# Reordering the first mixture-of-experts stage: the shared expert runs first and ungated, with new loading order, semaphore offsets and PSUM placement for the routing results

A Trainium2 kernel in raw Bass, reviewed for correctness before it was run.

## The reference

~~~python
import numpy as np
import jax
import jax.numpy as jnp
def _softmax(x, axis=-1):
    return jax.nn.softmax(x, axis=axis)
def _gelu(x):
    return jax.nn.gelu(x, approximate=True)
def _silu(x):
    return jax.nn.silu(x)
def _sigmoid(x):
    return jax.nn.sigmoid(x)
def _layernorm(x, axis=-1, eps=1e-05):
    m = jnp.mean(x, axis=axis, keepdims=True)
    v = jnp.var(x, axis=axis, keepdims=True)
    return (x - m) / jnp.sqrt(v + eps)
def _scatter_add(tgt, idx, src, axis=0):
    return tgt.at[idx].add(src)
def _segment_sum(src, seg, n):
    return jax.ops.segment_sum(src, seg, n)
kernel_name = 'mk_adaln_d2_jaxref_r8_a22627'
def setup_inputs(seed: int=0):
    np.random.seed(seed)
    _w = jnp.asarray
    def _L0_attn_setup():
        import jax, jax.numpy as jnp
        import numpy as np
        import math
        CTX_LEN = 96
        N_EMBD = 128
        def _depthwise_causal_conv(z, w, T, C):
            return jax.lax.conv_general_dilated(z, w, window_strides=(1,), padding=[(T - 1, 0)], feature_group_count=C, dimension_numbers=('NCH', 'OIH', 'NCH'))
        key = jax.random.key(seed)
        ks = jax.random.split(key, 8)
        B, T, C = (8, CTX_LEN, N_EMBD)
        x = jax.random.normal(ks[0], (B, T, C), dtype=jnp.float32)
        time_decay = jax.random.normal(ks[1], (C, 1), dtype=jnp.float32) * 0.1
        time_first = jnp.full((C, 1), math.log(0.3), dtype=jnp.float32)
        time_mix = jax.random.uniform(ks[2], (1, 1, C), dtype=jnp.float32)
        s = 0.02
        Wk = jax.random.normal(ks[3], (C, C), dtype=jnp.float32) * s
        Wv = jax.random.normal(ks[4], (C, C), dtype=jnp.float32) * s
        Wr = jax.random.normal(ks[5], (C, C), dtype=jnp.float32) * s
        Wo = jax.random.normal(ks[6], (C, C), dtype=jnp.float32) * s
        return {'x': x, 'time_decay': time_decay, 'time_first': time_first, 'time_mix': time_mix, 'Wk': Wk, 'Wv': Wv, 'Wr': Wr, 'Wo': Wo}
    _L0_attn_in = _L0_attn_setup()
    def _L0_ffn_setup():
        import jax, jax.numpy as jnp
        import numpy as np
        D_EMBED = 128
        D_FF = 512
        N_EXPERTS = 8
        TOP_K = 2
        N_SHARED = 1
        B, S = (2, 256)
        key = jax.random.key(seed)
        ks = jax.random.split(key, 12)
        sd = 1.0 / np.sqrt(D_EMBED)
        sf = 1.0 / np.sqrt(D_FF)
        return {'x': jax.random.normal(ks[0], (B, S, D_EMBED), dtype=jnp.float32), 'Wg': jax.random.normal(ks[1], (D_EMBED, N_EXPERTS), dtype=jnp.float32) * sd, 'bg': jnp.zeros((N_EXPERTS,), dtype=jnp.float32), 'W1': jax.random.normal(ks[2], (N_EXPERTS, D_EMBED, D_FF), dtype=jnp.float32) * sd, 'b1': jnp.zeros((N_EXPERTS, D_FF), dtype=jnp.float32), 'W2': jax.random.normal(ks[3], (N_EXPERTS, D_FF, D_EMBED), dtype=jnp.float32) * sf, 'b2': jnp.zeros((N_EXPERTS, D_EMBED), dtype=jnp.float32), 'Ws1': jax.random.normal(ks[4], (N_SHARED, D_EMBED, D_FF), dtype=jnp.float32) * sd, 'bs1': jnp.zeros((N_SHARED, D_FF), dtype=jnp.float32), 'Ws2': jax.random.normal(ks[5], (N_SHARED, D_FF, D_EMBED), dtype=jnp.float32) * sf, 'bs2': jnp.zeros((N_SHARED, D_EMBED), dtype=jnp.float32)}
    _L0_ffn_in = _L0_ffn_setup()
    _L0_c = _w((lambda *s: np.random.randn(*s).astype(np.float32) * 0.05)(1, 128))
    _L0_wmod = _w((lambda *s: np.random.randn(*s).astype(np.float32) * 0.05)(128, 6 * 128) * 128 ** (-0.5))
    def _L1_attn_setup():
        import jax, jax.numpy as jnp
        import numpy as np
        B, S, D, H = (2, 256, 128, 16)
        DK = D // H
        key = jax.random.key(seed)
        ks = jax.random.split(key, 7)
        s = 1.0 / np.sqrt(D)
        return {'x': jax.random.normal(ks[0], (B, S, D), dtype=jnp.float32), 'Wq': jax.random.uniform(ks[1], (D, D), jnp.float32, -s, s), 'bq': jax.random.uniform(ks[2], (D,), jnp.float32, -s, s), 'Wk': jax.random.uniform(ks[3], (D, D), jnp.float32, -s, s), 'bk': jax.random.uniform(ks[4], (D,), jnp.float32, -s, s), 'Wv': jax.random.uniform(ks[5], (D, D), jnp.float32, -s, s), 'bv': jax.random.uniform(ks[6], (D,), jnp.float32, -s, s)}
    _L1_attn_in = _L1_attn_setup()
    def _L1_ffn_setup():
        import jax, jax.numpy as jnp
        import numpy as np
        E = 8
        K = 2
        CF = 1.25
        key = jax.random.key(seed)
        kx, kr, kg, ku, kd = jax.random.split(key, 5)
        D, F = (128, 512)
        x = jax.random.normal(kx, (4, 256, D), dtype=jnp.float32)
        router_w = 0.02 * jax.random.normal(kr, (E, D), dtype=jnp.float32)
        wg = jax.random.normal(kg, (E, D, F), dtype=jnp.float32) / np.sqrt(D)
        wu = jax.random.normal(ku, (E, D, F), dtype=jnp.float32) / np.sqrt(D)
        wd = jax.random.normal(kd, (E, F, D), dtype=jnp.float32) / np.sqrt(F)
        return {'x': x, 'router_w': router_w, 'wg': wg, 'wu': wu, 'wd': wd}
    _L1_ffn_in = _L1_ffn_setup()
    _L1_c = _w((lambda *s: np.random.randn(*s).astype(np.float32) * 0.05)(1, 128))
    _L1_wmod = _w((lambda *s: np.random.randn(*s).astype(np.float32) * 0.05)(128, 6 * 128) * 128 ** (-0.5))
    _d = {'L0_attn_x': _L0_attn_in['x'], 'L0_attn_time_decay': _L0_attn_in['time_decay'], 'L0_attn_time_first': _L0_attn_in['time_first'], 'L0_attn_time_mix': _L0_attn_in['time_mix'], 'L0_attn_Wk': _L0_attn_in['Wk'], 'L0_attn_Wv': _L0_attn_in['Wv'], 'L0_attn_Wr': _L0_attn_in['Wr'], 'L0_attn_Wo': _L0_attn_in['Wo'], 'L0_ffn_Wg': _L0_ffn_in['Wg'], 'L0_ffn_bg': _L0_ffn_in['bg'], 'L0_ffn_W1': _L0_ffn_in['W1'], 'L0_ffn_b1': _L0_ffn_in['b1'], 'L0_ffn_W2': _L0_ffn_in['W2'], 'L0_ffn_b2': _L0_ffn_in['b2'], 'L0_ffn_Ws1': _L0_ffn_in['Ws1'], 'L0_ffn_bs1': _L0_ffn_in['bs1'], 'L0_ffn_Ws2': _L0_ffn_in['Ws2'], 'L0_ffn_bs2': _L0_ffn_in['bs2'], 'L0_c': _L0_c, 'L0_wmod': _L0_wmod, 'L1_attn_Wq': _L1_attn_in['Wq'], 'L1_attn_bq': _L1_attn_in['bq'], 'L1_attn_Wk': _L1_attn_in['Wk'], 'L1_attn_bk': _L1_attn_in['bk'], 'L1_attn_Wv': _L1_attn_in['Wv'], 'L1_attn_bv': _L1_attn_in['bv'], 'L1_ffn_router_w': _L1_ffn_in['router_w'], 'L1_ffn_wg': _L1_ffn_in['wg'], 'L1_ffn_wu': _L1_ffn_in['wu'], 'L1_ffn_wd': _L1_ffn_in['wd'], 'L1_c': _L1_c, 'L1_wmod': _L1_wmod}
    _x0 = _d['L0_attn_x']
    _d['L0_attn_x'] = jax.random.normal(jax.random.fold_in(jax.random.key(seed), 1), (1, 2048, 128), dtype=_x0.dtype)
    del _x0
    return _d
def reference(L0_attn_x, L0_attn_time_decay, L0_attn_time_first, L0_attn_time_mix, L0_attn_Wk, L0_attn_Wv, L0_attn_Wr, L0_attn_Wo, L0_ffn_Wg, L0_ffn_bg, L0_ffn_W1, L0_ffn_b1, L0_ffn_W2, L0_ffn_b2, L0_ffn_Ws1, L0_ffn_bs1, L0_ffn_Ws2, L0_ffn_bs2, L0_c, L0_wmod, L1_attn_Wq, L1_attn_bq, L1_attn_Wk, L1_attn_bk, L1_attn_Wv, L1_attn_bv, L1_ffn_router_w, L1_ffn_wg, L1_ffn_wu, L1_ffn_wd, L1_c, L1_wmod):
    def _L0_attn_ref(x, time_decay, time_first, time_mix, Wk, Wv, Wr, Wo):
        import jax, jax.numpy as jnp
        import numpy as np
        import math
        CTX_LEN = 96
        N_EMBD = 128
        def _depthwise_causal_conv(z, w, T, C):
            return jax.lax.conv_general_dilated(z, w, window_strides=(1,), padding=[(T - 1, 0)], feature_group_count=C, dimension_numbers=('NCH', 'OIH', 'NCH'))
        B, T, C = x.shape
        xs = jnp.pad(x, ((0, 0), (1, 0), (0, 0)))[:, :-1]
        xm = x * time_mix + xs * (1.0 - time_mix)
        k = jnp.einsum('btc,dc->bdt', xm, Wk)
        v = jnp.einsum('btc,dc->bdt', xm, Wv)
        r = jnp.einsum('btc,dc->btd', xm, Wr)
        k = jnp.exp(jnp.minimum(k, 60.0))
        kv = k * v
        time_curve = (jnp.arange(T - 1, dtype=jnp.float32) - (T - 2))[None, :]
        time_w = jnp.concatenate([jnp.exp(time_decay) * time_curve, time_first], axis=-1)
        w = jnp.exp(time_w)[:, None, :]
        wkv = _depthwise_causal_conv(kv, w, T, C)
        wk = _depthwise_causal_conv(k, w, T, C) + 1e-09
        rwkv = jax.nn.sigmoid(r) * jnp.swapaxes(wkv / wk, 1, 2)
        return jnp.einsum('btc,dc->btd', rwkv, Wo)
    def _L0_ffn_ref(x, Wg, bg, W1, b1, W2, b2, Ws1, bs1, Ws2, bs2):
        import jax, jax.numpy as jnp
        import numpy as np
        D_EMBED = 128
        D_FF = 512
        N_EXPERTS = 8
        TOP_K = 2
        N_SHARED = 1
        B, S = (2, 256)
        Bsz, Ssz, D = x.shape
        T = Bsz * Ssz
        xf = x.reshape(T, D)
        logits = xf @ Wg + bg
        probs = jax.nn.softmax(logits, axis=-1)
        scores, indices = jax.lax.top_k(probs, TOP_K)
        E = W1.shape[0]
        gate = jnp.zeros((T, E), dtype=x.dtype).at[jnp.arange(T)[:, None], indices].add(scores)
        y = jnp.zeros_like(xf)
        for e in range(E):
            h = jax.nn.gelu(xf @ W1[e] + b1[e], approximate=False)
            out = h @ W2[e] + b2[e]
            y = y + out * gate[:, e:e + 1]
        ns = Ws1.shape[0]
        shared = jnp.zeros_like(xf)
        for s in range(ns):
            shared = shared + (jax.nn.gelu(xf @ Ws1[s] + bs1[s], approximate=False) @ Ws2[s] + bs2[s])
        y = y + shared / ns
        return y.reshape(Bsz, Ssz, D)
    def _L1_attn_ref(x, Wq, bq, Wk, bk, Wv, bv):
        import jax, jax.numpy as jnp
        import numpy as np
        B, S, D, H = (2, 256, 128, 16)
        DK = D // H
        b, s, d = x.shape
        def proj(W, bias):
            return (jnp.einsum('bsd,ed->bse', x, W) + bias).reshape(b, s, H, DK).transpose(0, 2, 1, 3)
        q, k, v = (proj(Wq, bq), proj(Wk, bk), proj(Wv, bv))
        scores = jnp.einsum('bhqd,bhkd->bhqk', q, k) / np.sqrt(DK).astype(np.float32)
        causal = jnp.tril(jnp.ones((s, s), dtype=bool))
        scores = jnp.where(causal[None, None], scores, jnp.float32(-1000000000.0))
        attn = jax.nn.softmax(scores, axis=-1)
        out = jnp.einsum('bhqk,bhkd->bhqd', attn, v)
        return out.transpose(0, 2, 1, 3).reshape(b, s, d)
    def _L1_ffn_ref(x, router_w, wg, wu, wd):
        import jax, jax.numpy as jnp
        import numpy as np
        E = 8
        K = 2
        CF = 1.25
        B, L, D = x.shape
        xf = x.reshape(-1, D)
        N = xf.shape[0]
        capacity = max(1, int(CF * N / E))
        logits = xf @ router_w.T
        probs = jax.nn.softmax(logits, axis=-1)
        topw, topi = jax.lax.top_k(probs, K)
        topw = topw / (topw.sum(-1, keepdims=True) + 1e-06)
        fe = topi.reshape(-1)
        fw = topw.reshape(-1)
        ft = jnp.repeat(jnp.arange(N), K)
        order = jnp.lexsort((-fw, fe))
        se, sw, st = (fe[order], fw[order], ft[order])
        counts = jax.ops.segment_sum(jnp.ones_like(se), se, num_segments=E)
        starts = jnp.cumsum(counts) - counts
        rank = jnp.arange(N * K) - starts[se]
        keep = rank < capacity
        pos = jnp.where(keep, rank, capacity)
        disp = jnp.zeros((E, capacity + 1, D), x.dtype).at[se, pos].set(xf[st])
        disp = disp[:, :capacity]
        g = jnp.einsum('ecd,edf->ecf', disp, wg)
        u = jnp.einsum('ecd,edf->ecf', disp, wu)
        eo = jnp.einsum('ecf,efd->ecd', jax.nn.silu(g) * u, wd)
        gathered = eo[se, jnp.minimum(pos, capacity - 1)]
        contrib = gathered * (sw * keep.astype(x.dtype))[:, None]
        out = jnp.zeros_like(xf).at[st].add(contrib)
        return out.reshape(B, L, D)
    x = L0_attn_x
    mod = (_silu(L0_c) @ L0_wmod).reshape(L0_c.shape[0], 6, 1, -1)
    sa, ca, ga, sb, cb, gb = (mod[:, 0], mod[:, 1], mod[:, 2], mod[:, 3], mod[:, 4], mod[:, 5])
    ga = (2 * (ga >= 0) - 1) * jnp.maximum(jnp.abs(ga), 0.25)
    gb = (2 * (gb >= 0) - 1) * jnp.maximum(jnp.abs(gb), 0.25)
    h = _layernorm(x, axis=-1) * (1 + ca) + sa
    x = x + ga * _L0_attn_ref(h, L0_attn_time_decay, L0_attn_time_first, L0_attn_time_mix, L0_attn_Wk, L0_attn_Wv, L0_attn_Wr, L0_attn_Wo)
    h = _layernorm(x, axis=-1) * (1 + cb) + sb
    x = x + gb * _L0_ffn_ref(h, L0_ffn_Wg, L0_ffn_bg, L0_ffn_W1, L0_ffn_b1, L0_ffn_W2, L0_ffn_b2, L0_ffn_Ws1, L0_ffn_bs1, L0_ffn_Ws2, L0_ffn_bs2)
    mod = (_silu(L1_c) @ L1_wmod).reshape(L1_c.shape[0], 6, 1, -1)
    sa, ca, ga, sb, cb, gb = (mod[:, 0], mod[:, 1], mod[:, 2], mod[:, 3], mod[:, 4], mod[:, 5])
    ga = (2 * (ga >= 0) - 1) * jnp.maximum(jnp.abs(ga), 0.25)
    gb = (2 * (gb >= 0) - 1) * jnp.maximum(jnp.abs(gb), 0.25)
    h = _layernorm(x, axis=-1) * (1 + ca) + sa
    x = x + ga * _L1_attn_ref(h, L1_attn_Wq, L1_attn_bq, L1_attn_Wk, L1_attn_bk, L1_attn_Wv, L1_attn_bv)
    h = _layernorm(x, axis=-1) * (1 + cb) + sb
    x = x + gb * _L1_ffn_ref(h, L1_ffn_router_w, L1_ffn_wg, L1_ffn_wu, L1_ffn_wd)
    return x
_drawn_inputs = setup_inputs
def setup_inputs(seed=0):
    import zlib
    import numpy as np
    out = dict(_drawn_inputs(seed))
    spreads = {'L0_attn_time_first': (-1.2039728164672852, 0.6),
     'L0_ffn_bg': (0.0, 2.0),
     'L0_ffn_b1': (0.0, 2.0),
     'L0_ffn_b2': (0.0, 2.0),
     'L0_ffn_bs1': (0.0, 1.52),
     'L0_ffn_bs2': (0.0, 1.034)}
    factors = {'L0_attn_time_decay': 8.0,
     'L0_attn_time_mix': 8.0,
     'L0_attn_Wk': 8.0,
     'L0_attn_Wv': 8.0,
     'L0_attn_Wr': 8.0,
     'L0_attn_Wo': 8.0,
     'L1_attn_Wq': 6.384,
     'L1_attn_bq': 8.0,
     'L1_attn_Wk': 7.167,
     'L1_attn_bk': 64.0,
     'L1_attn_Wv': 3.282,
     'L1_attn_bv': 14.387}
    for name, (base, spread) in spreads.items():
        noise = np.random.default_rng([zlib.crc32(name.encode()), seed]).standard_normal(out[name].shape)
        drawn = base * np.exp(spread * noise) if base else spread * noise
        out[name] = jnp.asarray(drawn.astype(out[name].dtype))
    for name, factor in factors.items():
        out[name] = (out[name] * factor).astype(out[name].dtype)
    return out
~~~

## The kernel before

This version passed the check below.

Parts that the change does not touch are left out, as marked.

~~~python
from contextlib import ExitStack, contextmanager
import concourse.bass as bass
from concourse import mybir
F32 = mybir.dt.float32
BF16 = mybir.dt.bfloat16
I32 = mybir.dt.int32
ALU = mybir.AluOpType
ACT = mybir.ActivationFunctionType
AX = mybir.AxisListType
D = 128
NT = 2048
TB = 512
NB = NT // TB
NTILE = NT // 128
E = 8
F = 512
FC = F // 128
H = 16
DK = D // H
CAP = int(1.25 * NT / E)
LN_EPS = 1e-5
BIG = 3.0e38
STAGE = 6
QUAD = 4
NQ = H // QUAD
NBITS = 30
ROUND_BITS = 3
ROUNDS = NBITS // ROUND_BITS
NCAND = 2 ** ROUND_BITS - 1
ST = -(-CAP // 128)
NO_SLOT = 2 * E * ST * 128
ROW = D + 2
TD, TF, TM, C0, C1, BQ, BK = range(7)
SA, CA, GA, SB, CB, GB = range(6)
# ... lines 35 to 38 left out
def ln_tensor(pe, S, k, mean_ps, var_ps):
    def mean(b):
        pe.wait_ge(S.x_ready, 4 * k + b + 1)
        if b >= 2:
            pe.wait_ge(S.ln_centered, 4 * k + b - 1)
        pe.matmul(mean_ps[b % 2][:, :], S.mean_w[:, :], S.xT[:, blk(b)], start=True, stop=True).then_inc(S.ln_mean, 1)
    def variance(b):
        pe.wait_ge(S.ln_squared, 4 * k + b + 1)
        if b >= 2:
            pe.wait_ge(S.h_ready, 4 * k + b - 1)
        for u in range(4):
            last = pe.matmul(var_ps[b % 2][:, u:u + 1], S.sq[:, b % 2, blk(u, 128)], S.mean_w[:, 0:1], start=True, stop=True)
        last.then_inc(S.ln_var, 1)
    def spread(b):
        pe.wait_ge(S.ln_inverse, 4 * k + b + 1)
        for u in range(4):
            last = pe.matmul(var_ps[b % 2][:, blk(u, 128)], S.inv_sd[:, 4 * b + u:4 * b + u + 1].to_broadcast([128, 128]),
                             S.ident, start=True, stop=True)
        last.then_inc(S.ln_spread, 1)
    if k == 0:
# ... lines 59 to 68 left out
def ln_scalar(act, S, k, var_ps):
    def root(b):
        act.wait_ge(S.ln_var, 4 * k + b + 1)
        act.activation(S.inv_sd[:, blk(b, 4)], var_ps[b % 2][:, 0:4], ACT.Sqrt, bias=S.eps_col[:, :]).then_inc(S.ln_sd, 1)
    for b in range(NB):
        act.wait_ge(S.ln_centered, 4 * k + b + 1)
# ... lines 75 to 110 left out
def stage_mix(nc, S, A):
    with ExitStack() as ctx:
        sb = lambda n, s, d=F32: ctx.enter_context(nc.sbuf_tensor(n, s, d))
        ps = lambda n: ctx.enter_context(nc.psum_tensor(n, [128, TB], F32))
# ... lines 115 to 134 left out
        sem = S.sem
        w_in, c_exped, silu_done, mod_mm = sem("w_in"), sem("c_exped"), sem("silu_done"), sem("mod_mm")
        coef, xm_ready, kvr_ready, kmin_done = sem("coef"), sem("xm_ready"), sem("kvr_ready"), sem("kmin_done")
        kr_exped, kvr_read, rwkv_ready, o_ready = sem("kr_exped"), sem("kvr_read"), sem("rwkv_ready"), sem("o_ready")
# ... lines 139 to 141 left out
        def _(sp):
            sp.dma_start(S.cols[:, :], A["cols"]).then_inc(S.cols_in, 16)
            for b in range(NB):
                sp.dma_start(S.xT[:, blk(b)], A["xT"][:, blk(b)]).then_inc(S.x_in[b], 16)
            sp.dma_start(wmod[:, :, :], A["wmod"]).then_inc(w_in, 16)
            sp.dma_start(S.consts[:, :], A["consts"]).then_inc(S.const_in, 16)
            sp.dma_start(S.bits[:, :], A["bits"]).then_inc(S.const_in, 16)
            sp.dma_start(wmix[:, :, :], A["wmix"]).then_inc(w_in, 16)
            sp.dma_start(A["slots"].bitcast(I32).rearrange("(e r) w -> r e w", e=E),
                         A["empty_slots"].unsqueeze(1).to_broadcast([ST * 128, E, ROW])).then_inc(S.dram_init, 16)
# ... lines 152 to 154 left out
        def _(pe):
            pe.wait_ge(w_in, 32)
            pe.wait_ge(silu_done, 1)
            for layer in range(2):
                for j in range(6):
                    last = pe.matmul(o_ps[:, 6 * layer + j:6 * layer + j + 1], wmod[:, layer, blk(j, 128)],
                                     silu_c[:, layer:layer + 1], start=True, stop=True)
            last.then_inc(mod_mm, 1)
            ln_tensor(pe, S, 0, mean_ps, var_ps)
            for b in range(NB + 1):
                if b < NB:
# ... lines 166 to 168 left out
                    for j, bank in enumerate((k_ps, v_ps, r_ps)):
                        pe.matmul(bank[:, :], wmix[:, j, :], xm[:, b % 2, :], start=True, stop=True).then_inc(kvr_ready, 1)
                if b >= 1:
                    pe.wait_ge(rwkv_ready, b)
                    if b >= 2:
                        pe.wait_ge(S.x_ready, NB + b - 1)
                    pe.matmul(o_ps[:, :], wmix[:, 3, :], rwkv[:, (b - 1) % 2, :], start=True, stop=True).then_inc(o_ready, 1)
        @block.scalar
        def _(act):
# ... lines 178 to 193 left out
        def _(dve):
# ... lines 195 to 259 left out
            dve.wait_ge(S.x_ready, 2 * NB)
def router_tensor(pe, S, logits_ps, router_w, h_done, done):
    for t in range(NTILE):
        pe.wait_ge(S.h_ready, h_done + t // (NTILE // NB) + 1)
        last = pe.matmul(logits_ps[:, blk(t, E)], h_tile(S, t), router_w, start=True, stop=True)
    last.then_inc(done, 1)
def top2_vector(dve, S, link, R, to_exp, exped):
# ... lines 267 to 271 left out
    link(dve.tensor_reduce(R.m[:, :], R.p[:, :, :], AX.X, ALU.add))
    link(dve.reciprocal(R.m[:, :], R.m[:, :]))
    link(dve.tensor_tensor(R.p[:, :, :], R.p[:, :, :], wide(R.m[:, :]), ALU.mult))
    def pick(src, top, hot):
        link(dve.tensor_reduce(top, src, AX.X, ALU.max))
        link(dve.tensor_tensor(hot, src, wide(top), ALU.is_equal))
        link(dve.tensor_tensor(hot, hot, rev, ALU.mult))
        link(dve.tensor_reduce(R.m[:, :], hot, AX.X, ALU.max))
        link(dve.tensor_tensor(hot, hot, wide(R.m[:, :]), ALU.is_equal))
    pick(R.p[:, :, :], R.top1[:, :], R.sel[:, :, :])
    link(dve.scalar_tensor_tensor(R.rest[:, :, :], R.sel[:, :, :], -2.0, R.p[:, :, :], ALU.mult, ALU.add))
    pick(R.rest[:, :, :], R.top2[:, :], R.hot[:, :, :])
    link(dve.tensor_tensor(R.sel[:, :, :], R.sel[:, :, :], R.hot[:, :, :], ALU.add))
class Routing:
    def __init__(self, sb, k):
        self.p = sb(f"rt{k}_p", [128, NTILE, E])
        self.sel = sb(f"rt{k}_sel", [128, NTILE, E])
        self.hot = sb(f"rt{k}_hot", [128, NTILE, E])
        self.rest = sb(f"rt{k}_rest", [128, NTILE, E])
        self.gate = sb(f"rt{k}_gate", [128, E, NTILE])
        self.m = sb(f"rt{k}_m", [128, NTILE])
        self.top1 = sb(f"rt{k}_top1", [128, NTILE])
        self.top2 = sb(f"rt{k}_top2", [128, NTILE])
def stage_gelu_moe(nc, S, A):
    NE = E + 1
    gates_d = A["gates0"]
    with ExitStack() as ctx:
        sb = lambda n, s, d=F32: ctx.enter_context(nc.sbuf_tensor(n, s, d))
        ps = lambda n: ctx.enter_context(nc.psum_tensor(n, [128, TB], F32))
        R = Routing(sb, 0)
        wg = sb("wg0", [128, E])
        bgB = sb("bgB", [128, E])
        gate_rows = sb("gate_rows", [128, 128])
        ones_rows = sb("ones_rows", [NTILE, 128])
        gT = sb("gT", [NE, NT])
        b2 = sb("b2", [NE, D])
        w1 = [sb(f"w1_{p}", [128, F]) for p in range(2)]
        w2 = [sb(f"w2_{p}", [128, FC, D]) for p in range(2)]
        b1 = [sb(f"b1_{p}", [128, FC]) for p in range(2)]
        gB = [sb(f"gB_{p}", [128, NT]) for p in range(2)]
        hid = sb("hid", [128, 4, TB])
        gated = sb("gated", [128, 2 * FC, TB])
        y_ps = [ps(f"y{b}") for b in range(NB)]
        hid_ps = [ps(f"hid{n}") for n in range(4)]
        mean_ps, var_ps = hid_ps[0:2], hid_ps[2:4]
        logits_ps = y_ps[0][:, 0:NTILE * E]
        gate_ps = y_ps[1][:, 0:128]
        sem = S.sem
        rw_in, logits_done, to_exp, exped = sem("rw_in"), sem("logits0"), sem("to_exp0"), sem("exped0")
        gate_ready, gate_turned, rows_ready, rows_out, gT_in = (
            sem("gate0"), sem("gturn0"), sem("grow0"), sem("grow_out0"), sem("gT_in0"))
        w_in = [sem(f"w_in0_{p}") for p in range(2)]
        hid_ready, tdone = sem("hid_ready0"), sem("tdone2")
        gelu_done = sem("gelu0")
        gate_done = sem("gated0")
        gated_used = sem("used0")
        block = ctx.enter_context(nc.Block())
        @block.gpsimd
        def _(pool):
            for i in range(NQ):
                pool.memset(S.kop[:, QUAD * i:QUAD * (i + 1), :].bitcast(I32), 0).then_inc(S.k_zeroed, 1)
            pool.wait_ge(S.k_zeroed, NQ)
        @block.sync
        def _(sp):
            sp.dma_start(wg[:, :], A["wg0"]).then_inc(rw_in, 16)
            sp.dma_start(bgB[:, :], A["bg0"].to_broadcast([128, E])).then_inc(rw_in, 16)
            sp.dma_start(b2[:, :], A["b2_0"]).then_inc(rw_in, 16)
            def load_weights(e, p):
                sp.dma_start(w1[p][:, :], A["w1_0"][bass.ds(e, 1), :, :].rearrange("e p f -> (e p) f")).then_inc(w_in[p], 16)
                sp.dma_start(w2[p][:, :, :], A["w2_0"][bass.ds(e, 1), :, :].rearrange("e p (c d) -> (e p) c d", c=FC)).then_inc(w_in[p], 16)
                sp.dma_start(b1[p][:, :], A["b1_0"][bass.ds(e, 1), :, :].rearrange("e p f -> (e p) f")).then_inc(w_in[p], 16)
            def load_gate(e, p):
                sp.dma_start(gB[p][:, :], gates_d[bass.ds(e, 1), :].to_broadcast([128, NT])).then_inc(w_in[p], 16)
            load_weights(0, 0)
            load_weights(1, 1)
            sp.wait_ge(rows_ready, 1)
            sp.dma_start(gates_d[0:E, :].rearrange("e (c j) -> (e c) j", j=128), gate_rows[:, :]).then_inc(rows_out, 16)
            sp.dma_start(gates_d[E:NE, :].rearrange("e (c j) -> (e c) j", j=128), ones_rows[:, :]).then_inc(rows_out, 16)
            sp.wait_ge(rows_out, 32)
            sp.dma_start(gT[:, :], gates_d[:, :]).then_inc(gT_in, 16)
            load_gate(0, 0)
            load_gate(1, 1)
            def load(e, p):
                sp.wait_ge(gated_used, 16 * e - 8)
                load_weights(e, p)
                load_gate(e, p)
            with sp.Fori(2, E, 2) as e:
                load(e, 0)
                load(e + 1, 1)
            load(E, 0)
        @block.tensor
        def _(pe):
            ln_tensor(pe, S, 1, mean_ps, var_ps)
            pe.wait_ge(rw_in, 48)
            router_tensor(pe, S, logits_ps, wg[:, :], NB, logits_done)
            pe.wait_ge(gate_ready, 1)
            pe.transpose(gate_ps, R.gate[:, :, :].rearrange("p e c -> p (e c)"), S.ident).then_inc(gate_turned, 1)
            pe.wait_ge(rows_ready, 1)
            pe.wait_ge(gT_in, 16)
            for b in range(NB):
                pe.matmul(y_ps[b][:, :], b2[:, :], gT[:, blk(b)], start=True, stop=False, skip_group_check=True)
            def hidden(e, p, b):
                for f in range(FC):
                    n = FC * b + f
                    pe.wait_ge(gelu_done, 16 * e + n + 1)
                    pe.matmul(hid_ps[n % 4][:, :], w1[p][:, blk(f, 128)], h_block(S, b), start=True, stop=True).then_inc(hid_ready, 1)
            def back(e, p, b):
                for f in range(FC):
                    n = FC * b + f
                    pe.wait_ge(gate_done, 16 * e + n + 5)
                    pe.matmul(y_ps[b][:, :], w2[p][:, f, :], gated[:, n % (2 * FC), :], start=False,
                              stop=False, skip_group_check=True).then_inc(gated_used, 1)
            def expert(e, p, uses):
                pe.wait_ge(w_in[p], 64 * uses)
                hidden(e, p, 0)
                for b in range(NB):
                    if b + 1 < NB:
                        hidden(e, p, b + 1)
                    back(e, p, b)
            with pe.Fori(0, E // 2) as i:
                expert(2 * i, 0, i + 1)
                expert(2 * i + 1, 1, i + 1)
            expert(E, 0, E // 2 + 1)
        @block.scalar
        def _(act):
            ln_scalar(act, S, 1, var_ps)
            act.wait_ge(to_exp, 1)
            act.activation(R.p[:, :, :], R.p[:, :, :], ACT.Exp).then_inc(exped, 1)
            def expert(e, p, uses):
                act.wait_ge(w_in[p], 64 * uses)
                for n in range(4 * FC):
                    act.wait_ge(hid_ready, 16 * e + n + 1)
                    act.wait_ge(gate_done, 16 * e + n + 1)
                    act.activation(hid[:, n % 4, :], hid_ps[n % 4][:, :], ACT.Gelu,
                                   bias=b1[p][:, n % FC:n % FC + 1]).then_inc(gelu_done, 1)
            with act.Fori(0, E // 2) as i:
                expert(2 * i, 0, i + 1)
                expert(2 * i + 1, 1, i + 1)
            expert(E, 0, E // 2 + 1)
        @block.vector
        def _(dve):
            link = make_link(dve, tdone)
            link(dve.memset(ones_rows[:, :], 1.0))
            dve.memset(R.m[:, 0:1], 0.0).then_inc(gelu_done, 4)
            dve.memset(R.m[:, 1:2], 0.0).then_inc(gate_done, 4)
            dve.memset(R.m[:, 2:3], 0.0).then_inc(gated_used, 8)
            dve.wait_ge(gated_used, 8)
            ln_vector(dve, S, link, 1, mean_ps, var_ps, S.mod[:, CB:CB + 1], S.mod[:, SB:SB + 1])
            dve.wait_ge(rw_in, 48)
            dve.wait_ge(logits_done, 1)
            link(dve.tensor_tensor(R.p[:, :, :], logits_ps.rearrange("p (t e) -> p t e", e=E),
                                   bgB[:, :].unsqueeze(1).to_broadcast([128, NTILE, E]), ALU.add))
            top2_vector(dve, S, link, R, to_exp, exped)
            dve.tensor_tensor(R.gate[:, :, :].rearrange("p e c -> p c e"), R.sel[:, :, :], R.p[:, :, :],
                              ALU.mult).then_inc(gate_ready, 1)
            dve.wait_ge(gate_turned, 1)
            dve.tensor_copy(gate_rows[:, :], gate_ps).then_inc(rows_ready, 1)
            def expert(e, p, uses):
                dve.wait_ge(w_in[p], 64 * uses)
                for n in range(4 * FC):
                    dve.wait_ge(gelu_done, 16 * e + n + 5)
                    dve.wait_ge(gated_used, 16 * e + n + 1)
                    dve.tensor_tensor(gated[:, n % (2 * FC), :], hid[:, n % 4, :], gB[p][:, blk(n // FC)],
                                      ALU.mult).then_inc(gate_done, 1)
            with dve.Fori(0, E // 2) as i:
                expert(2 * i, 0, i + 1)
                expert(2 * i + 1, 1, i + 1)
            expert(E, 0, E // 2 + 1)
            dve.wait_ge(gated_used, 8 + 16 * NE)
            for b in range(NB):
                dve.scalar_tensor_tensor(S.xT[:, blk(b)], y_ps[b][:, :], S.mod[:, GB:GB + 1], S.xT[:, blk(b)],
                                         ALU.mult, ALU.add).then_inc(S.x_ready, 1)
            dve.wait_ge(S.x_ready, 3 * NB)
Q_PARTS = (0, 0, 0, 1, 1, 2)
K_PARTS = (0, 1, 2, 0, 1, 0)
KP = DK * len(Q_PARTS)
KM = KP + 3
VW = DK + 1
def stage_qkv(nc, S, A):
    with ExitStack() as ctx:
        sb = lambda n, s, d=F32: ctx.enter_context(nc.sbuf_tensor(n, s, d))
        ps = lambda n: ctx.enter_context(nc.psum_tensor(n, [128, TB], F32))
        wqkv = sb("wqkv", [128, 3, D])
        bvB = sb("bvB", [128, D])
        full = sb("qk_full", [128, 2, TB])
        parts = sb("parts_sb", [128, 2, 2, 3, TB], BF16)
        mean_ps = [ps("mean3a"), ps("mean3b")]
        var_ps = [ps("var3a"), ps("var3b")]
        qk_ps = [ps("qk0"), ps("qk1")]
        v_ps = [ps("v0"), ps("v1")]
        sem = S.sem
        w_in, qk_mm, full_done, part1, rest_done, part2, part3 = (
            sem("w_in3"), sem("qk_mm"), sem("full_done"), sem("part1"), sem("rest_done"), sem("part2"), sem("part3"))
        parts_out = [sem("parts_out0"), sem("parts_out1")]
        v_mm, v_done, tdone = sem("v_mm"), sem("v_done"), sem("tdone3")
        zeroed = sem("zeroed")
        block = ctx.enter_context(nc.Block())
        def q_rows(eng, b, first, end, done):
            for r in range(first, end):
                eng.dma_start(S.qop[DK * r:DK * (r + 1), :, blk(b)],
                              A["qk_parts"][0, Q_PARTS[r], :, :, blk(b)]).then_inc(done, 16)
        @block.gpsimd
        def _(pool):
            for i in range(NQ):
                pool.memset(S.qop[:, QUAD * i:QUAD * (i + 1), :].bitcast(I32), 0).then_inc(zeroed, 1)
            pool.wait_ge(zeroed, NQ)
            for b in range(NB):
                pool.wait_ge(parts_out[b % 2], 32 * (b // 2 + 1))
                q_rows(pool, b, 0, 3, S.ops_in_sw[b])
        @block.sync
        def _(sp):
            sp.dma_start(wqkv[:, :, :], A["wqkv"]).then_inc(w_in, 16)
            sp.dma_start(bvB[:, :], A["bv"].to_broadcast([128, D])).then_inc(w_in, 16)
            def store_parts(b):
                for j in range(2):
# ... lines 487 to 504 left out
        def _(pe):
            ln_tensor(pe, S, 2, mean_ps, var_ps)
            pe.wait_ge(w_in, 32)
            for b in range(NB):
                pe.wait_ge(S.h_ready, 2 * NB + b + 1)
                for j in range(2):
                    n = 2 * b + j
                    if n >= 2:
                        pe.wait_ge(full_done, n - 1)
                    pe.matmul(qk_ps[j][:, :], wqkv[:, j, :], h_block(S, b), start=True, stop=True).then_inc(qk_mm, 1)
                if b >= 2:
                    pe.wait_ge(v_done, b - 1)
                for u in range(TB // 128):
                    last = pe.matmul(v_ps[b % 2][:, blk(u, 128)], h_tile(S, 4 * b + u), wqkv[:, 2, :], start=True, stop=True)
                last.then_inc(v_mm, 1)
        @block.scalar
# ... lines 521 to 530 left out
        def _(dve):
            link = make_link(dve, tdone)
            link(dve.memset(S.v_all[:, :, :, DK:VW], 1.0))
            ln_vector(dve, S, link, 2, mean_ps, var_ps, S.mod[:, 6 + CA:7 + CA], S.mod[:, 6 + SA:7 + SA])
            dve.wait_ge(w_in, 32)
            for b in range(NB):
                for j in range(2):
# ... lines 538 to 559 left out
RING = 4
STEPS = [(g, kt, max(0, kt - 4 * g) * 128) for g in range(NB) for kt in range(4 * g + 4)]
TURN_DELAY = 3
CHUNKS = []
for _g in range(NB):
    _block = [("chunk", _t, _j, _c, 128 * (_c * (_t + 1) // (_g + 1)), 128 * ((_c + 1) * (_t + 1) // (_g + 1)))
              for _t in range(4 * _g, 4 * _g + 4) for _j in range(QUAD) for _c in range(_g + 1)]
    CHUNKS += _block if _g == 0 else _block[:TURN_DELAY] + [("turn", _g - 1)] + _block[TURN_DELAY:]
CHUNKS.append(("turn", NB - 1))
BLOCK_FIRST = [min(n for n, c in enumerate(CHUNKS) if c[0] == "chunk" and c[1] // 4 == g) for g in range(NB)]
BLOCK_LAST = [max(n for n, c in enumerate(CHUNKS) if c[0] == "chunk" and c[1] // 4 == g) for g in range(NB)]
NS, NCH = len(STEPS), len(CHUNKS)
CHUNK_COST = [c[5] - c[4] + 64 if c[0] == "chunk" else 64 for c in CHUNKS]
CHUNK_COST[-1] = 2048
LEAD = next(n for n in range(NCH) if 16 * sum(CHUNK_COST[:n]) >= LEAD_16THS * sum(CHUNK_COST))
def chunks_by_step():
# ... lines 576 to 579 left out
    for cost in step_cost:
        done += cost
        first = at
        while at < NCH and (spent + CHUNK_COST[order[at][0]] // 2) * sum(step_cost) <= done * total:
            spent += CHUNK_COST[order[at][0]]
            at += 1
# ... lines 586 to 588 left out
V_FIRST = 12
# ... lines 590 to 592 left out
def stage_attention(nc, S, A):
    with ExitStack() as ctx:
        sb = lambda n, s, d=F32: ctx.enter_context(nc.sbuf_tensor(n, s, d))
        ps = lambda n, w=TB: ctx.enter_context(nc.psum_tensor(n, [128, w], F32))
# ... lines 597 to 628 left out
        def _(sp):
# ... lines 630 to 644 left out
            max_rows(0, 1)
            with sp.Fori(0, NQ - 1) as i:
                max_rows(i, 2)
                store(i, 0)
# ... lines 649 to 670 left out
        def _(pe):
# ... lines 672 to 683 left out
            def chunk(at, i, ahead, n):
                pe.wait_ge(max_bank_free, i * NCH + (ahead * NCH + n + 1))
                bank = max_ps[n % RING]
                if CHUNKS[n][0] == "turn":
                    g = CHUNKS[n][1]
                    pe.wait_ge(neg_max_ready, i * NB + (ahead * NB + g + 1))
                    pe.transpose(bank[0:4 * QUAD, 0:128], neg_max[:, :, :].rearrange("p j t -> p (j t)"),
                                 S.ident).then_inc(scores_ready, 1)
                    return
                _, t, j, _, key, end = CHUNKS[n]
                head = (ahead * QUAD + j) * NT
                pe.matmul(bank[:, 0:end - key], qop[:, bass.ds(at + (head + 128 * t), 128)],
                          kop[:, bass.ds(at + (head + key), end - key)], start=True, stop=True).then_inc(scores_ready, 1)
            def scores(at, i, s, j):
                g, kt, off = STEPS[s]
                if kt == 0 and j == 0:
                    pe.wait_ge(max_rows_in[g % 2], i * (8 * NB) + 16 * (g // 2 + 1))
                n = QUAD * s + j
                pe.wait_ge(st_free, i * (QUAD * NS) + max(n + 1, 3))
                own = kt >= 4 * g
                last = pe.matmul(st_ps[n % 3][:, off:TB], kop[:, bass.ds(at + (j * NT + 128 * kt), 128)],
                                 qop[:, bass.ds(at + (j * NT + TB * g + off), TB - off)],
                                 start=True, stop=not own)
                if own:
                    last = pe.matmul(st_ps[n % 3][:, off:off + 128], causal_t[:, 0, :], causal_t[:, 1, :],
                                     start=False, stop=True)
                last.then_inc(st_ready, 1)
            def products(i, s):
                g, kt, off = STEPS[s]
                if s == 0:
                    pe.wait_ge(v_ready, 2 * i + 1)
                if kt == V_FIRST and g == NB - 1:
                    pe.wait_ge(v_ready, 2 * i + 2)
                if kt == 0:
# ... lines 718 to 733 left out
            def quad(i, next_too):
                for s in range(NS):
                    beside = [c for c in plan[s] if next_too or not c[1]]
                    with quad_offset(i, s) as at:
                        for j in range(QUAD):
                            scores(at, i, s, j)
                            for n, ahead in beside[j * len(beside) // QUAD:(j + 1) * len(beside) // QUAD]:
                                chunk(at, i, ahead, n)
                            if j == 2 and s:
                                products(i, s - 1)
                products(i, NS - 1)
            with pe.Fori(0, NQ - 1) as i:
                quad(i, True)
            quad(NQ - 1, False)
        @block.vector
        def _(dve):
# ... lines 750 to 754 left out
            def maxima(i, first):
                for n, c in enumerate(CHUNKS):
                    if c[0] == "turn":
                        split_maxima(i, first, n, c[1])
                        continue
# ... lines 760 to 766 left out
                    if end == 128 * (t + 1):
                        dve.tensor_tensor_reduce(masked[n % RING][:, 0:width], bank[:, 0:width], mask[:, TB - width:TB], 1.0,
                                                 -BIG, ALU.add, ALU.max, out).then_inc(max_bank_free, 1)
                    else:
                        dve.tensor_reduce(out, bank[:, 0:width], AX.X, ALU.max).then_inc(max_bank_free, 1)
                    if n in BLOCK_LAST:
                        g = BLOCK_LAST.index(n)
                        dve.wait_ge(max_bank_free, NCH * i + n + 1 + RING)
                        dve.tensor_reduce(neg_max[:, :, :], chunk_max[:, :, 4 * g:4 * g + 4, :], AX.X, ALU.max,
                                          negate=True).then_inc(neg_max_ready, 1)
            def split_maxima(i, first, n, g):
                dve.wait_ge(scores_ready, NCH * i + n + 1)
                if not (first and g < 2):
                    dve.wait_ge(max_rows_in[g % 2], i * (8 * NB) + 16 * (g // 2))
                parts = max_parts[:, g % 2, :, :]
# ... lines 782 to 791 left out
                dve.wait_ge(max_parts_ready, NB * i + g + 1)
            maxima(0, True)
            with dve.Fori(1, NQ) as i:
                maxima(i, False)
            link = make_link(dve, out_steps)
            for g in range(NB):
# ... lines 798 to 804 left out
        def _(act):
            def quad(i, first):
                for s, (g, kt, off) in enumerate(STEPS):
                    act.wait_ge(probs_free, NS * i + s + 1)
                    for j in range(QUAD):
                        n = QUAD * s + j
                        act.wait_ge(st_ready, i * (QUAD * NS) + n + 1)
                        act.activation(probs[:, s % 2, j, off:TB], st_ps[n % 3][:, off:TB], ACT.Exp,
                                       scale=DK ** -0.5).then_inc(st_free, 1)
                    if kt == 0 and g:
                        copy_sums(i, g - 1, first)
                copy_sums(i, NB - 1, first)
            def copy_sums(i, g, first):
                act.wait_ge(probs_free, NS * i + last_step[g] + 3)
                if not (first and g < 2):
                    act.wait_ge(o_out[g % 2], i * (32 * NB) + 64 * (g // 2))
                act.activation(o_sb[:, g % 2, :], o_ps[:, :], ACT.Copy).then_inc(o_free, 1)
            quad(0, True)
            with act.Fori(1, NQ) as i:
                quad(i, False)
        @block.gpsimd
        def _(pool):
# ... lines 827 to 830 left out
            gather(0, rest)
            with pool.Fori(1, NQ) as i:
                pool.wait_ge(probs_free, NS * i + (V_FIRST - NTILE + 2))
                gather(i, first)
                pool.wait_ge(probs_free, NS * i + 2)
                gather(i, rest)
def stage_swiglu_moe(nc, S, A):
    with ExitStack() as ctx:
        sb = lambda n, s, d=F32: ctx.enter_context(nc.sbuf_tensor(n, s, d))
        ps = lambda n: ctx.enter_context(nc.psum_tensor(n, [128, TB], F32))
        R = Routing(sb, 1)
# ... lines 842 to 866 left out
        act_g = sb("act_g", [128, 2, CAP])
        gated = sb("gated1", [128, 2 * FC, CAP])
        g_ps = [ps("g_ps0"), ps("g_ps1")]
        u_ps = [ps("u_ps0"), ps("u_ps1")]
        y_ps = [ps("y_ps0"), ps("y_ps1")]
        t_ps = [ps("t_ps0"), ps("t_ps1")]
        mean_ps, var_ps = g_ps, u_ps
        four_ps = g_ps + u_ps
        logits_ps = y_ps[0][:, 0:NTILE * E]
        turn_ps = y_ps[1][:, 0:128]
        total_ps = t_ps[0]
        slot_ps = t_ps[1][:, 0:128]
# ... lines 879 to 889 left out
        up_ready, silu_done = sem("up_ready"), sem("silu_done1")
        gate_done = sem("gated1_done")
        y_ready = sem("y_ready")
        y_scaled = sem("y_scaled")
# ... lines 894 to 900 left out
        def _(sp):
# ... lines 902 to 912 left out
            for i in range(E // 2):
                sp.dma_start(slot_rows[:, blk(i, 2 * ST), :],
                             A["slots"][blk(i, 2 * ST * 128), :].rearrange("(c p) w -> p c w", p=128)).then_inc(rows_in[i], 16)
            with sp.Fori(0, E // 2 - 1) as i:
                for p in range(2):
                    sp.wait_ge(up_ready, i * (2 * FC) + FC * (p + 1))
# ... lines 919 to 930 left out
        def _(pe):
            ln_tensor(pe, S, 3, mean_ps, var_ps)
            pe.wait_ge(rw_in, 32)
            router_tensor(pe, S, logits_ps, wr[:, :], 3 * NB, logits_done)
            for b in range(NB):
                for u in range(4):
                    last = pe.transpose(four_ps[b][:, blk(u, 128)], h_tile(S, 4 * b + u), S.ident)
                last.then_inc(h_turned, 1)
            pe.wait_ge(weights_ready, 1)
            pe.transpose(turn_ps, R.gate[:, :, :].rearrange("p e c -> p (e c)"), S.ident).then_inc(turned, 1)
            def total(n, weights, width):
                pe.wait_ge(counted, n)
                pe.matmul(total_ps[:, 0:width], weights, count[:, 0:width], start=True, stop=True).then_inc(totalled, 1)
            total(NCAND, S.same_expert, NCAND)
            with pe.Fori(1, ROUNDS) as r:
# ... lines 946 to 949 left out
            pe.wait_ge(slots_ready, 1)
            pe.transpose(slot_ps, rank[:, :], S.ident).then_inc(slots_turned, 1)
            pe.wait_ge(slot_ready, 2)
            for e in range(E):
# ... lines 954 to 961 left out
            pe.wait_ge(h_rows, NB)
            def hidden(i, k):
                p = k % 2
                x = x_slots[:, :, :].rearrange("p e s -> p (e s)")[:, bass.ds(i * (2 * ST * 128) + k * (ST * 128), CAP)]
                pe.wait_ge(gu_in[p], i * 32 + 32 * (k // 2 + 1))
                for f in range(FC):
                    pe.wait_ge(gate_done, i * (2 * FC) + (FC * k + f + 1))
                    pe.matmul(g_ps[f % 2][:, 0:CAP], wg[p][:, blk(f, 128)], x, start=True, stop=True)
                    pe.matmul(u_ps[f % 2][:, 0:CAP], wu[p][:, blk(f, 128)], x, start=True, stop=True).then_inc(up_ready, 1)
            def back(i, p):
                pe.wait_ge(d_in[p], i * 16 + 16)
                pe.wait_ge(y_scaled, i * 2 + (p + 1))
                pe.wait_ge(gate_done, i * (2 * FC) + (FC * p + FC + 2))
                for c in range(ST):
                    n = min(128, CAP - 128 * c)
# ... lines 977 to 996 left out
        def _(act):
# ... lines 998 to 1012 left out
            with act.Fori(0, E // 2) as i:
                for n in range(2 * FC):
                    act.wait_ge(gate_done, i * (2 * FC) + (n + 1))
                    act.wait_ge(up_ready, i * (2 * FC) + (n + 1))
                    act.activation(act_g[:, n % 2, :], g_ps[n % 2][:, 0:CAP], ACT.Silu).then_inc(silu_done, 1)
        @block.vector
        def _(dve):
            link = make_link(dve, tdone)
            dve.memset(R.m[:, 0:1], 0.0).then_inc(gate_done, 2)
            dve.memset(R.m[:, 1:2], 0.0).then_inc(y_scaled, 2)
            dve.wait_ge(gate_done, 2)
            dve.wait_ge(y_scaled, 2)
            ln_vector(dve, S, link, 3, mean_ps, var_ps, S.mod[:, 6 + CB:7 + CB], S.mod[:, 6 + SB:7 + SB])
# ... lines 1026 to 1078 left out
            for k, hot in enumerate((R.rest, R.hot)):
                link(dve.tensor_tensor(R.p[:, :, :], hot[:, :, :], slot_ps.rearrange("p (e c) -> p c e", e=E), ALU.mult))
                link(dve.tensor_reduce(slot_f[:, k, :], R.p[:, :, :], AX.X, ALU.add))
                dve.tensor_scalar(slot[:, k, :], slot_f[:, k, :], float(NO_SLOT), None, ALU.add).then_inc(slot_ready, 1)
            def gate(i, k):
                for f in range(FC):
                    n = FC * k + f
                    dve.wait_ge(silu_done, i * (2 * FC) + (n + 1))
                    dve.tensor_tensor(gated[:, n % (2 * FC), :], act_g[:, f % 2, :], u_ps[f % 2][:, 0:CAP],
                                      ALU.mult).then_inc(gate_done, 1)
            def scale(i, p, first):
                dve.wait_ge(y_ready, i * 2 + (p + 1))
# ... lines 1091 to 1094 left out
                for c in range(ST):
                    n = min(128, CAP - 128 * c)
                    ins = dve.tensor_scalar(y_rows[p][0:n, c, :], y_ps[p][0:n, blk(c, D)],
                                            slot_rows[0:n, bass.ds(at + c, 1), D], None, ALU.mult)
                    ins.then_inc(y_scaled if c == ST - 1 else scaled, 1)
            gate(0, 0)
            gate(0, 1)
# ... lines 1102 to 1117 left out
        def _(pool):
# ... lines 1119 to 1122 left out
            for k in range(2):
                pool.wait_ge(slot_ready, k + 1)
                for t in range(NTILE):
                    pool.indirect_dma_start(A["slots"], bass.IndirectOffsetOnAxis(slot[:, k, t:t + 1], 0), token_rows[:, t, k, :], None,
                                            bounds_check=E * ST * 128 - 1, oob_is_err=False).then_inc(scattered, 16)
            with pool.Fori(0, E // 2) as i:
                for p in range(2):
# ... lines 1130 to 1148 left out
def build(nc, A):
    with ExitStack() as ctx:
        S = Shared()
        sb = lambda n, s, d=F32: ctx.enter_context(nc.sbuf_tensor(n, s, d))
        S.sem = lambda n: ctx.enter_context(nc.semaphore(n))
# ... lines 1154 to 1181 left out
        if STAGE >= 4:
            with ExitStack() as ctx34:
                sb34 = lambda n, s, d=F32: ctx34.enter_context(nc.sbuf_tensor(n, s, d))
# ... lines 1185 to 1194 left out
def kernel(**inputs):
# ... lines 1196 to 1238 left out
    A = {n: nc.dram_tensor(f"in_{n}", a.shape, F32, kind="ExternalInput").ap() for n, a in arrays.items()}
# ... lines 1240 to 1247 left out
    for n, a in int_arrays.items():
        arrays[n] = cc(a.astype(np.int32))
        A[n] = nc.dram_tensor(f"in_{n}", a.shape, I32, kind="ExternalInput").ap()
    arrays["causal_t"] = cc(np.stack([np.eye(128), np.where(part[None, :] < part[:, None], -BIG, 0.0)], axis=1)
                            .astype(ml_dtypes.bfloat16))
    A["causal_t"] = nc.dram_tensor("in_causal_t", (128, 2, 128), BF16, kind="ExternalInput").ap()
    A["one_rows"] = nc.dram_tensor("in_one_rows", one_rows.shape, BF16, kind="ExternalInput").ap()
    A["gates0"] = nc.dram_tensor("gates0", (E + 1, NT), F32, kind="Internal").ap()
    A["qk_parts"] = nc.dram_tensor("qk_parts", (2, 3, DK, H, NT), BF16, kind="Internal").ap()
    A["max_rows"] = nc.dram_tensor("max_rows", (NB, 3, H, TB), BF16, kind="Internal").ap()
    A["attn_sums"] = nc.dram_tensor("attn_sums", (H, VW, NT), F32, kind="Internal").ap()
    A["slots"] = nc.dram_tensor("slots", (E * ST * 128, ROW), F32, kind="Internal").ap()
    A["y_sum"] = nc.dram_tensor("y_sum", (NT + ST * 128, D), F32, kind="Internal").ap()
    A["out"] = nc.dram_tensor("out", (D, NT), F32, kind="ExternalOutput").ap()
# ... lines 1262 to 1265 left out
~~~

## The change

The shared expert has a gate of one, so it needs no router output. The change runs it as turn 0 directly after the router matmuls, while VectorE is still working out the top-2 gates. ScalarE writes its Gelu straight into `gated`, and its first matmul per block opens the accumulation in `y_ps`. The eight routed experts follow as turns 1 to 8, with the bias matmul between, so TensorE no longer idles through the routing chain.

~~~diff
--- before.py
+++ after.py
@@ -313,10 +313,10 @@
         gated = sb("gated", [128, 2 * FC, TB])
         y_ps = [ps(f"y{b}") for b in range(NB)]
         hid_ps = [ps(f"hid{n}") for n in range(4)]
         mean_ps, var_ps = hid_ps[0:2], hid_ps[2:4]
-        logits_ps = y_ps[0][:, 0:NTILE * E]
-        gate_ps = y_ps[1][:, 0:128]
+        logits_ps = y_ps[NB - 1][:, 0:NTILE * E]
+        gate_ps = y_ps[NB - 1][:, NTILE * E:NTILE * E + 128]
         sem = S.sem
         rw_in, logits_done, to_exp, exped = sem("rw_in"), sem("logits0"), sem("to_exp0"), sem("exped0")
         gate_ready, gate_turned, rows_ready, rows_out, gT_in = (
             sem("gate0"), sem("gturn0"), sem("grow0"), sem("grow_out0"), sem("gT_in0"))
@@ -341,74 +341,88 @@
                 sp.dma_start(w2[p][:, :, :], A["w2_0"][bass.ds(e, 1), :, :].rearrange("e p (c d) -> (e p) c d", c=FC)).then_inc(w_in[p], 16)
                 sp.dma_start(b1[p][:, :], A["b1_0"][bass.ds(e, 1), :, :].rearrange("e p f -> (e p) f")).then_inc(w_in[p], 16)
             def load_gate(e, p):
                 sp.dma_start(gB[p][:, :], gates_d[bass.ds(e, 1), :].to_broadcast([128, NT])).then_inc(w_in[p], 16)
-            load_weights(0, 0)
-            load_weights(1, 1)
+            load_weights(E, 0)
+            load_weights(0, 1)
             sp.wait_ge(rows_ready, 1)
             sp.dma_start(gates_d[0:E, :].rearrange("e (c j) -> (e c) j", j=128), gate_rows[:, :]).then_inc(rows_out, 16)
             sp.dma_start(gates_d[E:NE, :].rearrange("e (c j) -> (e c) j", j=128), ones_rows[:, :]).then_inc(rows_out, 16)
             sp.wait_ge(rows_out, 32)
+            load_gate(0, 1)
             sp.dma_start(gT[:, :], gates_d[:, :]).then_inc(gT_in, 16)
-            load_gate(0, 0)
-            load_gate(1, 1)
-            def load(e, p):
-                sp.wait_ge(gated_used, 16 * e - 8)
-                load_weights(e, p)
-                load_gate(e, p)
-            with sp.Fori(2, E, 2) as e:
-                load(e, 0)
-                load(e + 1, 1)
+            def load(turn, p):
+                sp.wait_ge(gated_used, 16 * turn - 8)
+                load_weights(turn - 1, p)
+                load_gate(turn - 1, p)
+            with sp.Fori(2, E, 2) as turn:
+                load(turn, 0)
+                load(turn + 1, 1)
             load(E, 0)
         @block.tensor
         def _(pe):
             ln_tensor(pe, S, 1, mean_ps, var_ps)
             pe.wait_ge(rw_in, 48)
             router_tensor(pe, S, logits_ps, wg[:, :], NB, logits_done)
-            pe.wait_ge(gate_ready, 1)
-            pe.transpose(gate_ps, R.gate[:, :, :].rearrange("p e c -> p (e c)"), S.ident).then_inc(gate_turned, 1)
-            pe.wait_ge(rows_ready, 1)
-            pe.wait_ge(gT_in, 16)
-            for b in range(NB):
-                pe.matmul(y_ps[b][:, :], b2[:, :], gT[:, blk(b)], start=True, stop=False, skip_group_check=True)
-            def hidden(e, p, b):
+            def hidden(turn, p, b):
                 for f in range(FC):
                     n = FC * b + f
-                    pe.wait_ge(gelu_done, 16 * e + n + 1)
+                    pe.wait_ge(gelu_done, 16 * turn + n + 1)
                     pe.matmul(hid_ps[n % 4][:, :], w1[p][:, blk(f, 128)], h_block(S, b), start=True, stop=True).then_inc(hid_ready, 1)
             def back(e, p, b):
                 for f in range(FC):
                     n = FC * b + f
-                    pe.wait_ge(gate_done, 16 * e + n + 5)
-                    pe.matmul(y_ps[b][:, :], w2[p][:, f, :], gated[:, n % (2 * FC), :], start=False,
+                    if e is None:
+                        pe.wait_ge(gelu_done, n + 5)
+                    else:
+                        pe.wait_ge(gate_done, 16 * e + n + 5)
+                    pe.matmul(y_ps[b][:, :], w2[p][:, f, :], gated[:, n % (2 * FC), :], start=(e is None and f == 0),
                               stop=False, skip_group_check=True).then_inc(gated_used, 1)
-            def expert(e, p, uses):
-                pe.wait_ge(w_in[p], 64 * uses)
-                hidden(e, p, 0)
+            pe.wait_ge(w_in[0], 48)
+            hidden(0, 0, 0)
+            for b in range(NB):
+                if b + 1 < NB:
+                    hidden(0, 0, b + 1)
+                if b == NB - 2:
+                    pe.wait_ge(gate_ready, 1)
+                    pe.transpose(gate_ps, R.gate[:, :, :].rearrange("p e c -> p (e c)"), S.ident).then_inc(gate_turned, 1)
+                if b == NB - 1:
+                    pe.wait_ge(rows_ready, 1)
+                back(None, 0, b)
+            pe.wait_ge(gT_in, 16)
+            for b in range(NB):
+                pe.matmul(y_ps[b][:, :], b2[:, :], gT[:, blk(b)], start=False, stop=False, skip_group_check=True)
+            def expert(e, p, loaded):
+                pe.wait_ge(w_in[p], loaded)
+                hidden(e + 1, p, 0)
                 for b in range(NB):
                     if b + 1 < NB:
-                        hidden(e, p, b + 1)
+                        hidden(e + 1, p, b + 1)
                     back(e, p, b)
             with pe.Fori(0, E // 2) as i:
-                expert(2 * i, 0, i + 1)
-                expert(2 * i + 1, 1, i + 1)
-            expert(E, 0, E // 2 + 1)
+                expert(2 * i, 1, 64 * i + 64)
+                expert(2 * i + 1, 0, 64 * i + 112)
         @block.scalar
         def _(act):
             ln_scalar(act, S, 1, var_ps)
             act.wait_ge(to_exp, 1)
             act.activation(R.p[:, :, :], R.p[:, :, :], ACT.Exp).then_inc(exped, 1)
-            def expert(e, p, uses):
-                act.wait_ge(w_in[p], 64 * uses)
+            act.wait_ge(w_in[0], 48)
+            for n in range(4 * FC):
+                act.wait_ge(hid_ready, n + 1)
+                act.wait_ge(gated_used, n + 1)
+                act.activation(gated[:, n % (2 * FC), :], hid_ps[n % 4][:, :], ACT.Gelu,
+                               bias=b1[0][:, n % FC:n % FC + 1]).then_inc(gelu_done, 1)
+            def expert(e, p, loaded):
+                act.wait_ge(w_in[p], loaded)
                 for n in range(4 * FC):
-                    act.wait_ge(hid_ready, 16 * e + n + 1)
+                    act.wait_ge(hid_ready, 16 * e + n + 17)
                     act.wait_ge(gate_done, 16 * e + n + 1)
                     act.activation(hid[:, n % 4, :], hid_ps[n % 4][:, :], ACT.Gelu,
                                    bias=b1[p][:, n % FC:n % FC + 1]).then_inc(gelu_done, 1)
             with act.Fori(0, E // 2) as i:
-                expert(2 * i, 0, i + 1)
-                expert(2 * i + 1, 1, i + 1)
-            expert(E, 0, E // 2 + 1)
+                expert(2 * i, 1, 64 * i + 64)
+                expert(2 * i + 1, 0, 64 * i + 112)
         @block.vector
         def _(dve):
             link = make_link(dve, tdone)
             link(dve.memset(ones_rows[:, :], 1.0))
@@ -425,19 +439,18 @@
             dve.tensor_tensor(R.gate[:, :, :].rearrange("p e c -> p c e"), R.sel[:, :, :], R.p[:, :, :],
                               ALU.mult).then_inc(gate_ready, 1)
             dve.wait_ge(gate_turned, 1)
             dve.tensor_copy(gate_rows[:, :], gate_ps).then_inc(rows_ready, 1)
-            def expert(e, p, uses):
-                dve.wait_ge(w_in[p], 64 * uses)
+            def expert(e, p, loaded):
+                dve.wait_ge(w_in[p], loaded)
                 for n in range(4 * FC):
-                    dve.wait_ge(gelu_done, 16 * e + n + 5)
-                    dve.wait_ge(gated_used, 16 * e + n + 1)
+                    dve.wait_ge(gelu_done, 16 * e + n + 21)
+                    dve.wait_ge(gated_used, 16 * e + n + 17)
                     dve.tensor_tensor(gated[:, n % (2 * FC), :], hid[:, n % 4, :], gB[p][:, blk(n // FC)],
                                       ALU.mult).then_inc(gate_done, 1)
             with dve.Fori(0, E // 2) as i:
-                expert(2 * i, 0, i + 1)
-                expert(2 * i + 1, 1, i + 1)
-            expert(E, 0, E // 2 + 1)
+                expert(2 * i, 1, 64 * i + 64)
+                expert(2 * i + 1, 0, 64 * i + 112)
             dve.wait_ge(gated_used, 8 + 16 * NE)
             for b in range(NB):
                 dve.scalar_tensor_tensor(S.xT[:, blk(b)], y_ps[b][:, :], S.mod[:, GB:GB + 1], S.xT[:, blk(b)],
                                          ALU.mult, ALU.add).then_inc(S.x_ready, 1)
~~~

## The check

The check is the build for the chip, then a run in the instruction-level simulator with its race detector on. The run must end, and the outputs must be finite and agree with the reference within bounds. The ways it can end:

A. it passes
B. a data race: two accesses to the same memory (SBUF, PSUM or DRAM) that nothing orders, a PSUM bank conflict among them
C. a semaphore race: a wait that different increments can meet, or an increment or clear that is not ordered with a wait and can change what the wait sees
D. deadlock or hang: instructions wait on each other for ever, whether the build finds the cycle, the simulator stops, or the run times out
E. NaN or inf turns up in an output or on the way
F. wrong values: finite, but they differ from the reference by more than the check allows
G. a read of memory that was never written or still holds another tile's data, or an access out of bounds
H. the build refuses the kernel: no space, an operand or instruction that the hardware rules do not allow, or a check of the builder such as low-precision accumulation
I. the chip stops the program with an error

## The review, before the run

**PSUM bank `y_ps[3]`.** This is the riskiest part, since logits, turned gates and block 3's sum share one bank.
- The router matmuls write columns 0–127, and VectorE reads them after `logits_done`.
- The transpose writes columns 128–255 only after `pe.wait_ge(gate_ready, 1)`, which VectorE raises after it has consumed the logits.
- VectorE copies `gate_ps` out and raises `rows_ready`. TensorE waits for that at `if b == NB - 1` before `back(None, 0, 3)` touches the bank.
- Meanwhile TensorE writes `y_ps[0..2]` and `hid_ps`, which are other banks.

**Accumulation.** `start=(e is None and f == 0)` opens each of the four banks once, over all 128 partitions and 512 columns. The bias matmul and all experts then use `start=False`. The Trainium skill's PSUM page says a first matmul clears the written bits of its whole bank. No other start lands in a `y_ps` bank after its sum opens, because the transpose precedes `back(None, 0, 3)`.

**`hid_ps` reused from the layernorm.** `hidden(0, 0, 0)` no longer sits behind `rows_ready`. `router_tensor` has already waited for `h_ready` at NB+4 = 8, the last block's normalised output, so the variance banks are free. The mean banks are free through `ln_squared`, which follows `ln_centered`. `stage_swiglu_moe` reuses its layernorm banks right after its router in the same way.

**Semaphore counts** (initial values: `gelu_done` 4, `gate_done` 4, `gated_used` 8).
- Turn 0, TensorE: `hidden` n waits for `gelu_done` n+1, so Gelu n−4 has emptied the bank. `back` n waits for n+5, so Gelu n is written.
- Turn 0, ScalarE: write n waits for `gated_used` n+1, so slot n−8 has been read.
- Expert e, VectorE: `gelu_done` 16e+n+21 is 4+16+16e+n+1. `gated_used` 16e+n+17 frees the slot used eight steps earlier, which for e=0 includes ScalarE's writes.
- Expert e, others: ScalarE's `hid_ready` 16e+n+17 matches 16 increments from turn 0. `gate_done` keeps its old base because turn 0 adds nothing to it.
- The final wait, 8+16·9 = 152, is exactly the total.

**Weight buffers.**
- `w_in[0]` reaches 48, then 112, 176, 240, 304. `w_in[1]` reaches 64, 128, 192, 256. These match 48, `64 * i + 112` and `64 * i + 64` for i = 0..3.
- Every wait needs all increments issued so far.
- `load(turn, p)` waits for 16·turn−8, which means turn−2 has finished all its `back` matmuls. That covers `w1`, `w2`, `b1` and `gB`.
- Turns 2, 4, 6 and the trailing 8 load experts 1, 3, 5, 7 into buffer 0. Buffer 1 holds experts 0, 2, 4, 6. Index 8 is the shared expert, as before.

**Deadlock.**
- ScalarE waits for `to_exp` before the shared Gelus. VectorE gets there from `logits_done`, which TensorE raises before `hidden`.
- TensorE can fill four banks, then waits for ScalarE. By the `gate_ready` wait it has done all of `hidden` and `back` 0 and 1. `hidden` 15 needs Gelu 11, which needs `gated_used` 12 = 8+4, given by block 0.
- VectorE's routing needs nothing from turn 0 except that TensorE reaches the transpose.
- `gT_in` and `load_gate(0, 1)` need only `rows_ready`, then `rows_out` at 32.

**Semaphore races.** `gated_used` now has ScalarE as a waiter. VectorE's +8 precedes TensorE's increments through `dve.wait_ge(gated_used, 8)` and `h_ready`. DMA increments for a later use of a buffer start only after every waiter of the earlier use has passed.

**Numerics and initialisation.** Dropping a multiply by 1.0 leaves the shared expert unchanged. Its output bias still arrives through the ones row of `gT`. `hid` and `gB[0]` are first read after being written. The fp32 summation order changes slightly.

**Least trusted place.** `bass.ds(turn - 1, 1)` is an index with a subtraction from a loop register. `16 * e - 8` was already accepted in a wait, and the range 1..6 stays inside nine rows, so a refusal is unlikely.

Chances: A 91%, B 2%, C 2%, D 1%, E 0.5%, F 1%, G 0.5%, H 1.5%, I 0.5%.

Forecast: A.

## The result

The version passed the check.

## Which parts matter

Each of these was run through the same check:

- the change without its part at lines 367 to 376 (from `pe.wait_ge(gate_ready, 1)`) of the kernel before: passed the check
- the change without its part at lines 381 to 403 (from `pe.wait_ge(gate_done, 16 * e + n + 5)`) of the kernel before: deadlocked ("DeadlockException: Deadlock detected! / simulate(): machine quiescent with 6 timeline(s) still parked — deadlock: /   core 0 I-11468: parked on SemWait { wait: SyncWait { sync_type: semaphore, id: 141, ant_name: Some("w_in0_0"), wait_mode: sem_ge_reg, wait_value: None, wait_reg: Some("PE_tmp_600") }, receive_overhead_ns: 12 }")
- the change without its part at lines 429 to 439 (from `def expert(e, p, uses):`) of the kernel before: read memory that it had not written, or went out of bounds ("RuntimeError: Attempt to read data for sbuf tensor hid (id: 56) accessed memory that's uninitialized")

## Why

The version holds because the shared expert touches nothing that the routing chain still needs, and because the routed experts' waits on `gelu_done`, `hid_ready` and `gated_used`, which the shared turn raises, moved by one turn, while those on `gate_done`, which it does not raise, kept their base.

**Shared bank `y_ps[NB - 1]`.** Logits, turned gates and block 3's sum take turns in it. The transpose follows `pe.wait_ge(gate_ready, 1)`, which VectorE raises after reading the logits. `back(None, 0, 3)` follows `pe.wait_ge(rows_ready, 1)`, which VectorE raises by copying `gate_ps` out. Between the router and that wait, the transpose apart, TensorE writes only `hid_ps` and `y_ps[0..2]`.

Had `gate_ps` stayed in `y_ps[1]`, the transpose at `b == NB - 2` would overwrite part of block 1's open sum (not run). The logits in `y_ps[0]` would be less exposed: `back(None, 0, 0)` needs the first Gelu, which ScalarE issues after `act.wait_ge(to_exp, 1)`, and VectorE enters `top2_vector`, which takes `to_exp`, after its logits read.

**Opening the sums.** `start=(e is None and f == 0)` opens each bank once, and the bias is added later with `start=False`. The Trainium skill's page "PSUM — Partial Sum Buffer" says that a first matmul clears the written bits of the whole bank in the quadrants it writes and overwrites the elements of its own output, whose bits it sets, so that later matmuls without the flag add to them.

The first left-out run agrees. It keeps the old transpose, waits and `start=True` bias ahead of the shared expert, beside the new ones. The shared expert's `start` then discards that early bias, the later one counts once, and the run passed. So this part is about schedule: without it TensorE again waits for `gT_in` before the shared expert. Leaving `start=True` on the later bias would discard the shared expert's sum (not run).

**TensorE's and ScalarE's turn 0.** The second left-out run drops the shared turn together with the new transpose, while the old transpose is already gone. In code order, the sync engine issues `load_weights(E, 0)`, which brings `w_in[0]` to 48, then `load_weights(0, 1)`, and then stops at `sp.wait_ge(rows_ready, 1)`. VectorE stands at `dve.wait_ge(gate_turned, 1)`, ahead of the copy that raises `rows_ready`. TensorE goes from the router into the old loop, whose first `pe.wait_ge(w_in[p], 64 * uses)` needs 64.

TensorE therefore waits for the sync engine, the sync engine for VectorE, and VectorE for a transpose that is in no stream. Even with the transpose present, the next load into buffer 0 needs `gated_used` at 24. Only TensorE raises it from 8, after that same wait. The printed semaphore, `w_in0_0`, and its PE register match this wait.

**VectorE's offset.** Turn 0 adds 16 to `gelu_done` but writes `gated`, not `hid`. Product n of expert 0 therefore needs 4 + 16 + n + 1 = n + 21, as in `dve.wait_ge(gelu_done, 16 * e + n + 21)`. The third left-out run keeps n + 5, which the shared expert's Gelus already satisfy. VectorE was no longer held for the write of `hid`, and the run read it uninitialised. The old `gated_used` bound is 16 short as well.

**Weights.** `w_in[0]` goes 48, 112, 176, 240, 304 and `w_in[1]` goes 64, 128, 192, 256. These match 48, `64 * i + 112` and `64 * i + 64`. `load` waits for `16 * turn - 8`, the end of turn − 2.

**Not settled.** Both failing runs are half-applied changes (the third left-out run also keeps VectorE's old buffer order and `w_in` waits), so they show that the parts depend on each other, not how wide each margin is. The `y_ps[NB - 1]` move and the new load order were not left out by themselves. Which trip read `hid` too early is not shown.

## On a chip

The simulator pass leaves open how much TensorE idle time the new order saves on a chip; nothing shown measures it. The PSUM page says that two engines meeting in one bank and quadrant raise an error and mostly spoil data, so `y_ps[NB - 1]` relies on `logits_done`, `gate_ready`, `gate_turned` and `rows_ready`. `rows_ready` is attached to the copy that reads the bank; `gate_ready` is attached to the gate product, which comes later in VectorE's stream than the linked logits read.

## The review in hindsight

The forecast was right, and counting decided it. The step "`gelu_done` 16e+n+21 is 4+16+16e+n+1" is the one that the third left-out run bears out: with the old offset the read of `hid` is no longer held. The weight series from 48 and 64 is the other deciding step. The second left-out run parks at a `w_in0_0` wait that still asks for four transfers, where buffer 0 now starts with three.

The accumulation paragraph is consistent with the first left-out run, where a second, earlier bias was discarded by the shared expert's `start`.

The review put the shared PSUM bank first in risk and closed it with the two waits that order it. It named the `turn - 1` index as the least trusted place; the build accepted it. No real flaw shows. The layernorm bank argument leans partly on order in lines that are not printed, and the pass is consistent with it.

## What to carry to other kernels

When a new producer joins a running semaphore count, recompute every wait on that semaphore, above all in an engine that takes no part in the new turn: an offset one turn short is met by increments that stand for another buffer. When a buffer's first use moves fewer transfers than later uses, write out its semaphore series and match each wait to it. When partial sums move ahead of other users of a PSUM bank, check that each bank is opened once and that nothing opens it again afterwards.
